# A change to a kernel

A Trainium2 kernel in Tile for eight cores. Each change is traced through the code before it is run; then its result is given, and at the end why.

## The inputs

From the reference program:

~~~python
kernel_name = 'mk_prb_d1_jaxref_r2_1632b0'
~~~

The reference program's inputs, by name, type and shape, before any split over the cores:

~~~text
L0_attn_x: bfloat16 [8, 1024, 512]
L0_attn_wq: bfloat16 [512, 16, 32]
L0_attn_wk: bfloat16 [512, 16, 32]
L0_attn_wv: bfloat16 [512, 16, 32]
L0_attn_wo: bfloat16 [512, 512]
L0_attn_omega: bfloat16 [128, 32]
L0_attn_ln1_g: bfloat16 [512]
L0_attn_ln1_b: bfloat16 [512]
L0_attn_w1: bfloat16 [512, 2048]
L0_attn_b1: bfloat16 [2048]
L0_attn_w2: bfloat16 [2048, 512]
L0_attn_b2: bfloat16 [512]
L0_attn_ln2_g: bfloat16 [512]
L0_attn_ln2_b: bfloat16 [512]
L0_ffn_W_r: bfloat16 [512, 512]
L0_ffn_W_k: bfloat16 [512, 512]
L0_ffn_W_v: bfloat16 [512, 512]
L0_ffn_mu_r: bfloat16 [512]
L0_ffn_mu_k: bfloat16 [512]
~~~

## The kernel

This version passes the check below.

~~~python
import contextlib
import math
import numpy as np
import ml_dtypes
from concourse import bass, mybir
from concourse.libnrt import PhysicalAddress, get_dma_mask_from_physical, logical_to_physical_core_id
BF = mybir.dt.bfloat16
F32 = mybir.dt.float32
ACT = mybir.ActivationFunctionType
ALU = mybir.AluOpType
AX = mybir.AxisListType
S, D, H, K, M, FF = 1024, 512, 16, 32, 128, 2048
NT = S // 128
NC4 = D // 128
KA = K + 1
NARM = 256
def input_shard_spec():
    return {"L0_attn_x": (("core_a", "core_b", "hbm"), None, None)}
def _consts():
    p = np.arange(128)
    ident = np.eye(128)
    sel = np.zeros((128, 4, 128))
    for c in range(4):
        sel[(p % 16) == 4 * c + p // 32, c, :] = 1.0
    return np.concatenate([ident, sel.reshape(128, 512)], axis=1).astype(ml_dtypes.bfloat16)
def kernel(tc, ins, outs):
    nc = tc.nc
    out = outs[0]
    ins = {k: v[tuple(slice(None) for _ in v.shape)] for k, v in ins.items()}
    x = ins["L0_attn_x"]
    cst_d = nc.inline_tensor(_consts(), name="cst_tbl")
    sc = float(K) ** -0.25
    epsq = 1e-6 * math.sqrt(M)
    with (
        tc.tile_pool(name="w", bufs=1) as wp,
        tc.tile_pool(name="a", bufs=1) as ap_,
        tc.tile_pool(name="t", bufs=3) as tp,
        tc.tile_pool(name="sm", bufs=4) as sp,
        tc.tile_pool(name="ps", bufs=1, space=bass.MemoryType.PSUM) as ps,
        contextlib.ExitStack() as exitstack,
    ):
        NB = {"pj": 2, "tr": 1, "pk": 1}
        def bank(name, tag, shape=(128, 512), dt=F32):
            return ps.tile(list(shape), dt, name=name, tag=tag, bufs=NB[tag])
        cur = {}
        def ka(name, shape=(128, 512), dt=F32):
            return cur["pool"].tile(list(shape), dt, name=name, tag="ka", bufs=4)
        def phase(name):
            return tc.tile_pool(name=name, bufs=1, space=bass.MemoryType.PSUM)
        x_sb = ap_.tile([128, NT, D], BF, name="x_sb")
        xr_ = x[0].rearrange("(i p) d -> p i d", p=128)
        cst = wp.tile([128, 640], BF, name="cst")
        jnk = wp.tile([128, 1], F32, name="jnk")
        nc.gpsimd.memset(jnk[:], 1.0)
        mh = wp.tile([128, NT], F32, name="mh")
        nc.gpsimd.memset(mh[:], -0.5)
        nc.gpsimd.tensor_tensor(jnk[:], jnk[:], mh[:, 0:1], ALU.pow)
        wqkv = wp.tile([128, 3, 4, D], BF, name="wqkv", tag="wA")
        wk, wv, wq = wqkv[:, 0], wqkv[:, 1], wqkv[:, 2]
        om_l = wp.tile([128, 4, K], BF, name="om_l")
        vec = wp.tile([32, 128], BF, name="vec")
        f2 = lambda a: a.rearrange("d h k -> d (h k)")
        wap = lambda a: a.rearrange("(a p) n -> p a n", p=128)
        nc.sync.dma_start(out=x_sb[:, 0:1], in_=xr_[:, 0:1])
        nc.scalar.dma_start(out=x_sb[:, 1:2], in_=xr_[:, 1:2])
        nc.sync.dma_start(out=x_sb[:, 2:4], in_=xr_[:, 2:4])
        nc.scalar.dma_start(out=cst[:], in_=cst_d[:, :])
        nc.sync.dma_start(out=x_sb[:, 4:6], in_=xr_[:, 4:6])
        nc.sync.dma_start(out=x_sb[:, 6:8], in_=xr_[:, 6:8])
        nc.scalar.dma_start(out=om_l[:], in_=ins["L0_attn_omega"].unsqueeze(1).to_broadcast([128, 4, K]))
        nc.sync.dma_start(out=wk, in_=wap(f2(ins["L0_attn_wk"])))
        nc.sync.dma_start(out=wv, in_=wap(f2(ins["L0_attn_wv"])))
        nc.sync.dma_start(out=wq, in_=wap(f2(ins["L0_attn_wq"])))
        o = 0
        vec2 = wp.tile([4, 128], BF, name="vec2")
        for nm in ("L0_ffn_mu_r", "L0_ffn_mu_k", "L0_attn_ln1_g", "L0_attn_ln1_b", "L0_attn_b2", "L0_attn_b1"):
            a = ins[nm]
            n = min(a.shape[0] // 128, 12)
            nc.sync.dma_start(out=vec[o:o + n, :], in_=a.rearrange("(a p) -> a p", p=128)[0:n])
            o += n
        nc.sync.dma_start(out=vec2[:], in_=ins["L0_attn_b1"].rearrange("(a p) -> a p", p=128)[12:16])
        r4 = lambda name: tp.tile([128, 4, 512], BF, name=name, tag="r4", bufs=4)
        wk_r, wr_r, wv_r = r4("wk_r"), r4("wr_r"), r4("wv_r")
        for t_, nm in ((wk_r, "W_k"), (wr_r, "W_r"), (wv_r, "W_v")):
            nc.sync.dma_start(out=t_[:], in_=wap(ins["L0_ffn_" + nm]))
        wo = wp.tile([128, 4, D], BF, name="wo")
        nc.sync.dma_start(out=wo[:], in_=wap(ins["L0_attn_wo"]))
        w1 = wp.tile([128, 4, FF], BF, name="w1")
        nc.sync.dma_start(out=w1[:], in_=wap(ins["L0_attn_w1"]))
        g2b = wp.tile([128, D], BF, name="g2b")
        lb2b = wp.tile([128, D], BF, name="lb2b")
        nc.sync.dma_start(out=g2b[:], in_=ins["L0_attn_ln2_g"].partition_broadcast(128))
        nc.sync.dma_start(out=lb2b[:], in_=ins["L0_attn_ln2_b"].partition_broadcast(128))
        ident = cst[:, 0:128]
        sel = cst[:, 128:640].rearrange("p (c m) -> p c m", c=4)
        def rstd_of(mv, n, eps):
            ve = sp.tile([128, n], F32, name="ve", tag=f"ve{n}")
            nc.vector.tensor_scalar(ve[:], mv[:, :, 1], eps, None, ALU.add)
            rs = sp.tile([128, n], F32, name="rs", tag=f"rs{n}")
            nc.gpsimd.tensor_tensor(rs[:], ve[:], mh[:, 0:n], ALU.pow)
            return rs
        xn = ap_.tile([128, NT, D], BF, name="xn")
        xnZ = ap_.tile([128, NC4, S + 2], BF, name="xnZ")
        xnT, xpT = xnZ[:, :, 2:S + 2], xnZ[:, :, 1:S + 1]
        omB = wp.tile([128, 4, 128], BF, name="omB")
        omT = wp.tile([128, 128], BF, name="omT")
        bones = wp.tile([128, 4], BF, name="bones")
        epsw = wp.tile([128, 128], BF, name="epsw")
        vA = ap_.tile([128, NT, H, KA], BF, name="vA", tag="vA")
        nc.gpsimd.memset(omB[:], 0.0)
        nc.gpsimd.memset(bones[:], 0.0)
        nc.gpsimd.memset(epsw[:], epsq)
        nc.gpsimd.memset(xnZ[:, :, 0:2], 0.0)
        for j in range(4):
            nc.gpsimd.memset(bones[32 * j:32 * j + 32, j:j + 1], 1.0)
        nc.gpsimd.memset(vA[:, :, :, K:KA], 1.0)
        omB_ = omB[:].rearrange("p a m -> p (a m)")
        ln = {}
        def ln0_stats(i):
            mv = sp.tile([128, 1, 2], F32, name="mv", tag="mv1")
            st = sp.tile([128, 6], F32, name="st", tag="st")
            nc.vector.bn_stats(st[:], x_sb[:, i])
            nc.vector.bn_aggr(mv[:, 0], st[:])
            ln[i] = mv, rstd_of(mv, 1, 1e-5)
        def ln0_norm(i):
            mv, rs = ln[i]
            nc.vector.tensor_scalar(xn[:, i], x_sb[:, i], mv[:, 0, 0:1], rs[:, 0:1], ALU.subtract, ALU.mult)
            tr = ka("xnt", (128, 4, 128), BF)
            for c in range(4):
                nc.tensor.transpose(tr[:, c], xn[:, i, 128 * c:128 * c + 128], ident)
            nc.scalar.copy(xnT[:, :, 128 * i:128 * i + 128], tr[:])
        def constants():
            tr = bank("omt", "tr", (128, 128), BF)
            nc.tensor.transpose(tr[:], om_l[:].rearrange("p a k -> p (a k)"), ident)
            nc.vector.tensor_copy(omT[:], tr[:])
            for j in range(4):
                nc.vector.tensor_copy(omB[32 * j:32 * j + 32, j, :], omT[32 * j:32 * j + 32, :])
        qT = ap_.tile([128, 4, S], BF, name="qT")
        qsq = ap_.tile([128, NT, 4, 4], F32, name="qsq")
        kS, kT, nsq = {}, {}, {}
        qS = {}
        def proj(w, c, hf, dst, sqd, eng):
            p = bank("proj", "pj")
            t = slice(512 * hf, 512 * hf + 512)
            for kk in range(4):
                nc.tensor.matmul(p[:], w[:, kk, 128 * c:128 * c + 128], xnT[:, kk, t], start=kk == 0, stop=kk == 3)
            if eng is nc.scalar:
                nc.scalar.activation(dst[:, t], p[:], ACT.Copy, scale=sc)
            else:
                nc.vector.tensor_scalar(dst[:, t], p[:], sc, None, ALU.mult)
            nc.gpsimd.tensor_tensor(sqd[:, t], dst[:, t], dst[:, t], ALU.mult)
        def square_sums(src, hf, dst):
            sq = bank("sq", "tr", (128, 4, 4))
            for i in range(4):
                t = 512 * hf + 128 * i
                nc.tensor.matmul(sq[:, i], src[:, t:t + 128], bones[:], start=True, stop=True)
            nc.vector.tensor_scalar(dst, sq[:], -0.5, None, ALU.mult)
        def k_proj(c, hf):
            if hf == 0:
                kT[c] = tp.tile([128, S], BF, name="kT", tag="kT", bufs=2)
                kS[c] = tp.tile([128, S], BF, name="kS", tag="kS", bufs=2)
                nsq[c] = sp.tile([128, NT, 4], F32, name="nsq", tag="nsq")
            proj(wk, c, hf, kT[c], kS[c], nc.scalar)
            square_sums(kS[c], hf, nsq[c][:, 4 * hf:4 * hf + 4])
        def q_proj(c, hf):
            qS = tp.tile([128, S], BF, name="qS", tag="qS", bufs=1)
            proj(wq, c, hf, qT[:, c], qS, nc.vector)
            square_sums(qS, hf, qsq[:, 4 * hf:4 * hf + 4, c])
        def v_proj(i):
            p = bank("vp", "pj")
            for kk in range(4):
                nc.tensor.matmul(p[:], xnT[:, kk, 128 * i:128 * i + 128], wv[:, kk], start=kk == 0, stop=kk == 3)
            if i % 2:
                nc.vector.tensor_copy(vA[:, i, :, 0:K], p[:].rearrange("p (h k) -> p h k", k=K))
            else:
                nc.scalar.copy(vA[:, i, :, 0:K], p[:].rearrange("p (h k) -> p h k", k=K))
            if i == 0:
                nc.gpsimd.tensor_copy(vs[:], vA[:, 0])
            else:
                nc.gpsimd.tensor_tensor(vs[:], vs[:], vA[:, i], ALU.add)
        kv = ap_.tile([128, H, KA], BF, name="kv")
        vs = ap_.tile([128, H, KA], BF, name="vs")
        acc = {}
        def k_step(c, i):
            if i == 0:
                acc[c] = bank("acc", "pk", (128, 4, KA))
            p = ka("k1")[:]
            nc.tensor.matmul(p, kT[c][:, 128 * i:128 * i + 128], omB_, start=True, stop=True)
            nb = sp.tile([128, 4], F32, name="nb", tag="nb")
            nc.vector.reduce_max(nb[:], p.rearrange("p (a m) -> p a m", a=4), axis=AX.X, negate=True)
            nc.vector.tensor_tensor(nb[:], nb[:], nsq[c][:, i], ALU.add)
            e = tp.tile([128, 4, M], BF, name="e", tag="e")
            for j in range(4):
                nc.scalar.activation(e[:, j], p[:, 128 * j:128 * j + 128], ACT.Exp, bias=nb[:, j:j + 1])
            for j in range(4):
                nc.tensor.matmul(acc[c][:, j], e[:, j], vA[:, i, 4 * c + j], start=i == 0 and j == 0, stop=False,
                                 skip_group_check=True)
            if i == NT - 1:
                nc.tensor.matmul(acc[c][:], epsw[:], vs[:, 4 * c:4 * c + 4], start=False, stop=True,
                                 skip_group_check=True)
                nc.vector.tensor_copy(kv[:, 4 * c:4 * c + 4], acc[c][:])
        mxq = ap_.tile([128, NT, 4, 4], F32, name="mxq")
        def q_max(c, i):
            p = ka("q1")[:] if i < 4 else bank("q1", "pj")[:]
            nc.tensor.matmul(p, qT[:, c, 128 * i:128 * i + 128], omB_, start=True, stop=True)
            nc.vector.reduce_max(mxq[:, i, c], p.rearrange("p (a m) -> p a m", a=4), axis=AX.X, negate=True)
        def q_bias(hf):
            i0 = 4 * hf
            nb = sp.tile([128, 4, 16], F32, name="nb16", tag="nb16", bufs=2)
            nc.vector.tensor_tensor(nb[:], qsq[:, i0:i0 + 4].rearrange("p t a b -> p t (a b)"),
                                    mxq[:, i0:i0 + 4].rearrange("p t a b -> p t (a b)"), ALU.add)
            hl = sp.tile([128, 4, 4, 2, 16], BF, name="hl", tag="hl", bufs=2)
            nbb = nb[:].unsqueeze(2).to_broadcast([128, 4, 4, 16])
            nc.vector.tensor_copy(hl[:, :, :, 0], nbb)
            nc.vector.tensor_tensor(hl[:, :, :, 1], nbb, hl[:, :, :, 0], ALU.subtract)
            tr = bank("bTt", "tr", (128, 4, 128), BF)
            for i in range(4):
                nc.tensor.transpose(tr[:, i], hl[:, i].rearrange("p a b c -> p (a b c)"), ident)
            bT = tp.tile([128, 512], BF, name="bT", tag="bT", bufs=2)
            nc.vector.tensor_copy(bT[:], tr[:].rearrange("p a b -> p (a b)"))
            return bT
        def q_exp(hf, eT, bT, c):
            t0 = 512 * hf
            KA4 = cur["pool"].tile([128, 4, 512], F32, name="q2", tag="q2", bufs=1)
            for j in range(4):
                r = slice(32 * j, 32 * j + 32)
                nc.tensor.matmul(KA4[:, j], omT[r, :], qT[r, c, t0:t0 + 512], start=True, stop=False)
            for j in range(4):
                r = slice(32 * j, 32 * j + 32)
                nc.tensor.matmul(KA4[:, j], sel[r, c], bT[r, :], start=False, stop=True)
            nc.scalar.activation(eT[:, 4 * c:4 * c + 4], KA4[:], ACT.Exp)
        def e_tile():
            return tp.tile([128, H, 512], BF, name="eT", tag="big", bufs=2)
        vecT = wp.tile([128, 36], F32, name="vecT")
        muR, muK, g1, b1c, b2c, bff = (vecT[:, 0:4], vecT[:, 4:8], vecT[:, 8:12], vecT[:, 12:16], vecT[:, 16:20],
                                       vecT[:, 20:36])
        def vectors():
            tr = bank("vct", "tr", (128, 36), BF)
            nc.tensor.transpose(tr[:, 0:32], vec[:], ident[0:32, 0:32])
            nc.tensor.transpose(tr[:, 32:36], vec2[:], ident[0:4, 0:4])
            nc.vector.tensor_copy(vecT[:], tr[:])
        aTs, xhs, x1Ts, x1bs = {}, {}, {}, {}
        def at1(ti, eT):
            sl = slice(128 * (ti % 4), 128 * (ti % 4) + 128)
            att = tp.tile([128, H, K], BF, name="att", tag="att", bufs=2)
            for g in range(2):
                nm = ka("nm", (128, 8, KA))
                nc.tensor.matmul(nm[:], epsw[:], kv[:, 8 * g:8 * g + 8], start=True, stop=False,
                                 skip_group_check=True)
                for h in range(8):
                    nc.tensor.matmul(nm[:, h], eT[:, 8 * g + h, sl], kv[:, 8 * g + h], start=False, stop=h == 7,
                                     skip_group_check=True)
                rd = sp.tile([128, 8], F32, name="rd", tag="rd")
                nc.vector.reciprocal(rd[:], nm[:, :, K])
                nc.vector.tensor_tensor(att[:, 8 * g:8 * g + 8], nm[:, :, 0:K],
                                        rd[:].unsqueeze(2).to_broadcast([128, 8, K]), ALU.mult)
            tr = bank("att_t", "tr", (128, 4, 128), BF)
            for c in range(4):
                nc.tensor.transpose(tr[:, c], att[:, 4 * c:4 * c + 4].rearrange("p a b -> p (a b)"), ident)
            aT = tp.tile([128, 4, 128], BF, name="aT", tag="aT", bufs=2)
            nc.vector.tensor_copy(aT[:], tr[:])
            aTs[ti] = aT
        def at2(ti):
            aT = aTs[ti]
            y = bank("wo", "pk")
            nc.tensor.matmul(y[:], ident, xn[:, ti], start=True, stop=False)
            for c in range(4):
                nc.tensor.matmul(y[:], aT[:, c], wo[:, c], start=False, stop=c == 3)
            st = sp.tile([128, 6], F32, name="st", tag="st")
            mv = sp.tile([128, 1, 2], F32, name="mv1", tag="mv1")
            nc.vector.bn_stats(st[:], y[:])
            nc.vector.bn_aggr(mv[:, 0], st[:])
            rs = rstd_of(mv, 1, 1e-6)
            xh = tp.tile([128, D], BF, name="xh", tag="xh", bufs=2)
            nmr = sp.tile([128, 1], F32, name="nmr", tag="nmr")
            nc.vector.scalar_tensor_tensor(nmr[:], mv[:, 0, 0:1], -1.0, rs[:], ALU.mult, ALU.mult)
            nc.scalar.activation(xh[:], y[:], ACT.Identity, bias=nmr[:], scale=rs[:])
            xhs[ti] = xh
        def at3(ti):
            hf = ti // 4
            if ti % 4 == 0:
                x1Ts[hf], x1bs[hf] = r4("x1T"), r4("x1b")
            sl = slice(128 * (ti % 4), 128 * (ti % 4) + 128)
            tr = bank("xh_t", "tr", (128, 4, 128), BF)
            for c in range(4):
                nc.tensor.transpose(tr[:, c], xhs[ti][:, 128 * c:128 * c + 128], ident)
            x1T, x1b = x1Ts[hf], x1bs[hf]
            for c in range(4):
                nc.vector.tensor_scalar(x1T[:, c, sl], tr[:, c], g1[:, c:c + 1], b1c[:, c:c + 1], ALU.mult, ALU.add)
            if ti % 4 == 3:
                for c in range(4):
                    nc.gpsimd.tensor_scalar(x1b[:, c], x1T[:, c], b2c[:, c:c + 1], 0.0, ALU.add, ALU.add)
        gTs = {}
        def f1(hf, f):
            if f == 0:
                gTs[hf] = tp.tile([128, 16, 512], BF, name="gT", tag="big", bufs=2)
            x1T, gT = x1Ts[hf], gTs[hf]
            p = bank("w1", "pj")[:] if hf == 0 else ka("w1")[:]
            for kk in range(4):
                nc.tensor.matmul(p, w1[:, kk, 128 * f:128 * f + 128], x1T[:, kk], start=kk == 0, stop=kk == 3)
            nc.scalar.activation(gT[:, f], p, ACT.Gelu, bias=bff[:, f:f + 1])
        def f2nd(ti, send):
            hf = ti // 4
            gT, x1b = gTs[hf], x1bs[hf]
            sl = slice(128 * (ti % 4), 128 * (ti % 4) + 128)
            y = bank("w2", "pj")
            nc.tensor.matmul(y[:], gT[:, 0, sl], w2[:, 0], start=True, stop=False, skip_group_check=True)
            for c in range(4):
                nc.tensor.matmul(y[:, 128 * c:128 * c + 128], x1b[:, c, sl], ident, start=False, stop=False,
                                 skip_group_check=True)
            for f in range(1, 16):
                nc.tensor.matmul(y[:], gT[:, f, sl], w2[:, f], start=False, stop=f == 15, skip_group_check=True)
            st = sp.tile([128, 6], F32, name="st", tag="st")
            mv = sp.tile([128, 1, 2], F32, name="mv1", tag="mv1")
            nc.vector.bn_stats(st[:], y[:])
            nc.vector.bn_aggr(mv[:, 0], st[:])
            rs = rstd_of(mv, 1, 1e-6)
            z = tp.tile([128, D], BF, name="z", tag="z", bufs=2)
            nc.vector.tensor_scalar(z[:], y[:], mv[:, 0, 0:1], rs[:], ALU.subtract, ALU.mult)
            nc.vector.tensor_tensor(z[:], z[:], g2b[:], ALU.mult)
            send(ti, z)
        F = x_sb
        xrT = ap_.tile([128, 4, S], BF, name="xrT")
        xkT = ap_.tile([128, 4, S], BF, name="xkT")
        WkT = wp.tile([128, 4, D], BF, name="WkT")
        WrT = wp.tile([128, 4, D], BF, name="WrT")
        WvT = wp.tile([128, 4, D], BF, name="WvT")
        kacts = {}
        def w_tr(t, w, hb):
            tr = bank("wT", "pj", (128, 2, 4, 128), BF)
            for c in range(2):
                for dch in range(4):
                    cc = 2 * hb + c
                    nc.tensor.transpose(tr[:, c, dch], w[:, dch, 128 * cc:128 * cc + 128], ident)
            src = tr[:].rearrange("p c d m -> p c (d m)")
            nc.vector.tensor_copy(t[:, 2 * hb:2 * hb + 2], src)
        def mix(c):
            dT = tp.tile([128, S], BF, name="dT", tag="dT", bufs=1)
            nc.gpsimd.tensor_tensor(dT[:], xnT[:, c], xpT[:, c], ALU.subtract)
            nc.vector.scalar_tensor_tensor(xkT[:, c], dT[:], muK[:, c:c + 1], xpT[:, c], ALU.mult, ALU.add)
            nc.vector.scalar_tensor_tensor(xrT[:, c], dT[:], muR[:, c:c + 1], xpT[:, c], ALU.mult, ALU.add)
        def rw_k(hf, dch):
            if not kacts:
                both = ap_.tile([128, 2, 4, 512], BF, name="kact", tag="vA")
                kacts[0], kacts[1] = both[:, 0], both[:, 1]
            p = bank("rk", "pj")
            t0 = 512 * hf
            for kk in range(4):
                nc.tensor.matmul(p[:], WkT[:, kk, 128 * dch:128 * dch + 128], xkT[:, kk, t0:t0 + 512],
                                 start=kk == 0, stop=kk == 3)
            rl = tp.tile([128, 512], BF, name="rl", tag="rl", bufs=2)
            nc.scalar.activation(rl[:], p[:], ACT.Relu, scale=math.sqrt(0.5))
            nc.vector.tensor_tensor(kacts[hf][:, dch], rl[:], rl[:], ALU.mult)
        def rw_o(ti):
            kact = kacts[ti // 4]
            sl = slice(128 * (ti % 4), 128 * (ti % 4) + 128)
            p = bank("rr", "pj")
            for kk in range(4):
                nc.tensor.matmul(p[:], xrT[:, kk, 128 * ti:128 * ti + 128], WrT[:, kk], start=kk == 0, stop=kk == 3)
            th = tp.tile([128, D], BF, name="th", tag="th", bufs=2)
            nc.scalar.activation(th[:], p[:], ACT.Tanh, scale=0.5)
            p = bank("rv", "pj")
            for kk in range(4):
                nc.tensor.matmul(p[:], kact[:, kk, sl], WvT[:, kk], start=kk == 0, stop=kk == 3)
            fo = tp.tile([128, D], BF, name="fo", tag="fo", bufs=2)
            nc.vector.scalar_tensor_tensor(fo[:], th[:], 1.0, p[:], ALU.add, ALU.mult)
            nc.gpsimd.tensor_tensor(fo[:], fo[:], x_sb[:, ti], ALU.add)
            nc.gpsimd.tensor_tensor(F[:, ti], fo[:], lb2b[:], ALU.add)
        land = nc.dram_tensor("land", [8, S, D], BF)
        fin = ap_.tile([128, 4, D], BF, name="fin")
        ENG = mybir.EngineType
        with phase("ph_k") as cur["pool"]:
            with tc.manual_schedule(engines={ENG.PE, ENG.Activation, ENG.DVE, ENG.Pool}):
                for i in range(NT + 1):
                    if i < NT:
                        ln0_stats(i)
                    if i > 0:
                        ln0_norm(i - 1)
                    if i == 5:
                        constants()
                        k_proj(0, 0)
                k_proj(0, 1)
            for i in range(NT):
                v_proj(i)
                k_step(0, i)
                if i in (3, 5):
                    k_proj(1, i // 2 - 1)
            qs = []
            for c in range(4):
                qs += [(q_proj, c, 0)] + [(q_max, c, i) for i in range(4)]
            done = 0
            for c in range(1, 4):
                for i in range(NT):
                    k_step(c, i)
                    if c < 3 and i in (2, 4):
                        k_proj(c + 1, i // 2 - 1)
                    n = len(qs) * (8 * (c - 1) + i + 1) // 24
                    while done < n:
                        f, a, b = qs[done]
                        f(a, b)
                        done += 1
        vectors()
        eT0, eT1 = e_tile(), e_tile()
        with phase("ph_q") as cur["pool"]:
            bT0 = q_bias(0)
            for c in range(4):
                q_exp(0, eT0, bT0, c)
                q_proj(c, 1)
                for i in range(4, 8):
                    q_max(c, i)
                mix(c)
            w2 = wp.tile([128, 16, D], BF, name="w2", tag="wA")
            nc.sync.dma_start(out=w2[:], in_=wap(ins["L0_attn_w2"]))
            bT1 = q_bias(1)
            for t_, w_ in ((WkT, wk_r), (WrT, wr_r), (WvT, wv_r)):
                w_tr(t_, w_, 0)
                w_tr(t_, w_, 1)
            for c in range(4):
                q_exp(1, eT1, bT1, c)
                rw_k(0, c)
        cur["pool"] = exitstack.enter_context(phase("ph_a"))
        for i in range(4):
            at1(i, eT0)
            if i >= 1:
                at2(i - 1)
            if i >= 2:
                at3(i - 2)
            rw_k(1, i)
        at2(3)
        at3(2)
        rw_o(0)
        rw_o(1)
        at3(3)
        rw_o(2)
        rw_o(3)
        for i in range(4, 8):
            at1(i, eT1)
            for f in range(4 * i - 16, 4 * i - 12):
                f1(0, f)
            if i >= 5:
                at2(i - 1)
            if i >= 6:
                at3(i - 2)
        at2(7)
        at3(6)
        at3(7)
        for i in range(4, 8):
            rw_o(i)
        with tc.collective(replica_groups=[list(range(8))], shared_outs=[land[:, :, :]], sems=6) as cc:
            PIECE = {1: (0, 2), 3: (2, 2), 4: (4, 1), 5: (5, 1), 6: (6, 1), 7: (7, 1)}
            order = sorted(PIECE)
            def send(ti, z):
                f_ = fin[:, ti % 4]
                nc.vector.tensor_tensor(f_, z[:], F[:, ti], ALU.add)
                if ti not in PIECE:
                    return
                g = order.index(ti)
                u0, un = PIECE[ti]
                f = fin[:, u0 % 4:u0 % 4 + un]
                rows = slice(128 * u0, 128 * (u0 + un))
                nc.sync.dma_start(out=out[0, rows, :].rearrange("(u p) d -> p u d", p=128), in_=f)
                for arm in tc.SwitchCoreId([mybir.EngineType.Pool, mybir.EngineType.SP], n=NARM):
                    rank = arm.logical % 8
                    if rank == 0:
                        cc.wait_entry_barrier(synchronizes=[])
                        cc.wait_inc(cc.sems[g], 80, acquire=[land[:, rows, :]])
                        nc.sync.dma_start(out=out[1:8, rows, :].rearrange("r s d -> r (s d)"),
                                          in_=land[1:8, rows, :].rearrange("r s d -> r (s d)"))
                        continue
                    dst = logical_to_physical_core_id(arm.logical % 128 - rank, arm.node_id_4, trn_type="TRN2")
                    pa = PhysicalAddress.from_phys(dst)
                    cc.remote_dma(land[rank, rows, :].rearrange("(u p) d -> p u d", p=128), f,
                                  remote_sem=cc.sems[g], pid=pa.pnc, routing_id=pa.rid,
                                  dma_engine_mask=get_dma_mask_from_physical(arm.pa.phys, dst))
            for hf in range(2):
                for f in range(16):
                    f1(hf, f)
                for i in range(4):
                    f2nd(4 * hf + i, send)
~~~

## The check

Each version is built for the chip and then run in the instruction-level simulator with its race detector on. The run must end, and the outputs must be finite and agree with the reference within bounds. A version can fail by a data race, a semaphore race, a deadlock, NaN or inf, wrong values, a read of memory that it has not written, or a refusal by the build. The simulator fills memory that was never written with NaN and refuses most reads of bytes that still belong to an earlier tile. Tile gives a tile its slot at its first write; tiles of one tag take their slots in the order in which the code first writes them, while other ready work may be reordered; a deadlock over slots is found when the kernel is built.

## Change 1, to the kernel above

~~~diff
--- before.py
+++ after.py
@@ -43,8 +43,8 @@
         def bank(name, tag, shape=(128, 512), dt=F32):
             return ps.tile(list(shape), dt, name=name, tag=tag, bufs=NB[tag])
         cur = {}
-        def ka(name, shape=(128, 512), dt=F32):
-            return cur["pool"].tile(list(shape), dt, name=name, tag="ka", bufs=4)
+        def ka(name, shape=(128, 512), dt=F32, tag="ka", n=4):
+            return cur["pool"].tile(list(shape), dt, name=name, tag=tag, bufs=n)
         def phase(name):
             return tc.tile_pool(name=name, bufs=1, space=bass.MemoryType.PSUM)
         x_sb = ap_.tile([128, NT, D], BF, name="x_sb")
@@ -68,8 +68,8 @@
         nc.sync.dma_start(out=x_sb[:, 4:6], in_=xr_[:, 4:6])
         nc.sync.dma_start(out=x_sb[:, 6:8], in_=xr_[:, 6:8])
         nc.scalar.dma_start(out=om_l[:], in_=ins["L0_attn_omega"].unsqueeze(1).to_broadcast([128, 4, K]))
+        nc.sync.dma_start(out=wv, in_=wap(f2(ins["L0_attn_wv"])))
         nc.sync.dma_start(out=wk, in_=wap(f2(ins["L0_attn_wk"])))
-        nc.sync.dma_start(out=wv, in_=wap(f2(ins["L0_attn_wv"])))
         nc.sync.dma_start(out=wq, in_=wap(f2(ins["L0_attn_wq"])))
         o = 0
         vec2 = wp.tile([4, 128], BF, name="vec2")
@@ -125,7 +125,7 @@
         def ln0_norm(i):
             mv, rs = ln[i]
             nc.vector.tensor_scalar(xn[:, i], x_sb[:, i], mv[:, 0, 0:1], rs[:, 0:1], ALU.subtract, ALU.mult)
-            tr = ka("xnt", (128, 4, 128), BF)
+            tr = ka("xnt", (128, 4, 128), BF, "k1", 3)
             for c in range(4):
                 nc.tensor.transpose(tr[:, c], xn[:, i, 128 * c:128 * c + 128], ident)
             nc.scalar.copy(xnT[:, :, 128 * i:128 * i + 128], tr[:])
@@ -139,7 +139,7 @@
         qsq = ap_.tile([128, NT, 4, 4], F32, name="qsq")
         kS, kT, nsq = {}, {}, {}
         qS = {}
-        def proj(w, c, hf, dst, sqd, eng):
+        def proj(w, c, hf, dst, sqd, eng, sq_eng):
             p = bank("proj", "pj")
             t = slice(512 * hf, 512 * hf + 512)
             for kk in range(4):
@@ -148,7 +148,10 @@
                 nc.scalar.activation(dst[:, t], p[:], ACT.Copy, scale=sc)
             else:
                 nc.vector.tensor_scalar(dst[:, t], p[:], sc, None, ALU.mult)
-            nc.gpsimd.tensor_tensor(sqd[:, t], dst[:, t], dst[:, t], ALU.mult)
+            if sq_eng is nc.scalar:
+                nc.scalar.activation(sqd[:, t], p[:], ACT.Square, scale=sc)
+            else:
+                nc.gpsimd.tensor_tensor(sqd[:, t], dst[:, t], dst[:, t], ALU.mult)
         def square_sums(src, hf, dst):
             sq = bank("sq", "tr", (128, 4, 4))
             for i in range(4):
@@ -160,20 +163,20 @@
                 kT[c] = tp.tile([128, S], BF, name="kT", tag="kT", bufs=2)
                 kS[c] = tp.tile([128, S], BF, name="kS", tag="kS", bufs=2)
                 nsq[c] = sp.tile([128, NT, 4], F32, name="nsq", tag="nsq")
-            proj(wk, c, hf, kT[c], kS[c], nc.scalar)
+            proj(wk, c, hf, kT[c], kS[c], nc.scalar, nc.scalar if c == 0 else nc.gpsimd)
+        def k_sq(c, hf):
             square_sums(kS[c], hf, nsq[c][:, 4 * hf:4 * hf + 4])
         def q_proj(c, hf):
-            qS = tp.tile([128, S], BF, name="qS", tag="qS", bufs=1)
-            proj(wq, c, hf, qT[:, c], qS, nc.vector)
-            square_sums(qS, hf, qsq[:, 4 * hf:4 * hf + 4, c])
+            if hf == 0:
+                qS[c] = tp.tile([128, S], BF, name="qS", tag="qS", bufs=2)
+            proj(wq, c, hf, qT[:, c], qS[c], nc.vector, nc.gpsimd)
+        def q_sq(c, hf):
+            square_sums(qS[c], hf, qsq[:, 4 * hf:4 * hf + 4, c])
         def v_proj(i):
             p = bank("vp", "pj")
             for kk in range(4):
                 nc.tensor.matmul(p[:], xnT[:, kk, 128 * i:128 * i + 128], wv[:, kk], start=kk == 0, stop=kk == 3)
-            if i % 2:
-                nc.vector.tensor_copy(vA[:, i, :, 0:K], p[:].rearrange("p (h k) -> p h k", k=K))
-            else:
-                nc.scalar.copy(vA[:, i, :, 0:K], p[:].rearrange("p (h k) -> p h k", k=K))
+            nc.scalar.copy(vA[:, i, :, 0:K], p[:].rearrange("p (h k) -> p h k", k=K))
             if i == 0:
                 nc.gpsimd.tensor_copy(vs[:], vA[:, 0])
             else:
@@ -181,17 +184,24 @@
         kv = ap_.tile([128, H, KA], BF, name="kv")
         vs = ap_.tile([128, H, KA], BF, name="vs")
         acc = {}
-        def k_step(c, i):
-            if i == 0:
-                acc[c] = bank("acc", "pk", (128, 4, KA))
-            p = ka("k1")[:]
-            nc.tensor.matmul(p, kT[c][:, 128 * i:128 * i + 128], omB_, start=True, stop=True)
+        live = {}
+        def k_a(c, i):
+            p = ka("k1", tag="k1", n=3)
+            nc.tensor.matmul(p[:], kT[c][:, 128 * i:128 * i + 128], omB_, start=True, stop=True)
             nb = sp.tile([128, 4], F32, name="nb", tag="nb")
-            nc.vector.reduce_max(nb[:], p.rearrange("p (a m) -> p a m", a=4), axis=AX.X, negate=True)
+            nc.vector.reduce_max(nb[:], p[:].rearrange("p (a m) -> p a m", a=4), axis=AX.X, negate=True)
             nc.vector.tensor_tensor(nb[:], nb[:], nsq[c][:, i], ALU.add)
+            live[c, i] = p, nb
+        def k_b(c, i):
+            p, nb = live[c, i]
             e = tp.tile([128, 4, M], BF, name="e", tag="e")
             for j in range(4):
                 nc.scalar.activation(e[:, j], p[:, 128 * j:128 * j + 128], ACT.Exp, bias=nb[:, j:j + 1])
+            live[c, i] = e
+        def k_c(c, i):
+            e = live.pop((c, i))
+            if i == 0:
+                acc[c] = bank("acc", "pk", (128, 4, KA))
             for j in range(4):
                 nc.tensor.matmul(acc[c][:, j], e[:, j], vA[:, i, 4 * c + j], start=i == 0 and j == 0, stop=False,
                                  skip_group_check=True)
@@ -201,7 +211,7 @@
                 nc.vector.tensor_copy(kv[:, 4 * c:4 * c + 4], acc[c][:])
         mxq = ap_.tile([128, NT, 4, 4], F32, name="mxq")
         def q_max(c, i):
-            p = ka("q1")[:] if i < 4 else bank("q1", "pj")[:]
+            p = ka("q1", tag="q1", n=1)[:] if i < 4 else bank("q1", "pj")[:]
             nc.tensor.matmul(p, qT[:, c, 128 * i:128 * i + 128], omB_, start=True, stop=True)
             nc.vector.reduce_max(mxq[:, i, c], p.rearrange("p (a m) -> p a m", a=4), axis=AX.X, negate=True)
         def q_bias(hf):
@@ -333,12 +343,16 @@
                     cc = 2 * hb + c
                     nc.tensor.transpose(tr[:, c, dch], w[:, dch, 128 * cc:128 * cc + 128], ident)
             src = tr[:].rearrange("p c d m -> p c (d m)")
-            nc.vector.tensor_copy(t[:, 2 * hb:2 * hb + 2], src)
+            nc.scalar.copy(t[:, 2 * hb:2 * hb + 2], src)
         def mix(c):
             dT = tp.tile([128, S], BF, name="dT", tag="dT", bufs=1)
             nc.gpsimd.tensor_tensor(dT[:], xnT[:, c], xpT[:, c], ALU.subtract)
             nc.vector.scalar_tensor_tensor(xkT[:, c], dT[:], muK[:, c:c + 1], xpT[:, c], ALU.mult, ALU.add)
-            nc.vector.scalar_tensor_tensor(xrT[:, c], dT[:], muR[:, c:c + 1], xpT[:, c], ALU.mult, ALU.add)
+            if c < 2:
+                nc.vector.scalar_tensor_tensor(xrT[:, c], dT[:], muR[:, c:c + 1], xpT[:, c], ALU.mult, ALU.add)
+            else:
+                nc.gpsimd.tensor_tensor(xrT[:, c], dT[:], muR[:, c:c + 1].to_broadcast([128, S]), ALU.mult)
+                nc.gpsimd.tensor_tensor(xrT[:, c], xrT[:, c], xpT[:, c], ALU.add)
         def rw_k(hf, dch):
             if not kacts:
                 both = ap_.tile([128, 2, 4, 512], BF, name="kact", tag="vA")
@@ -369,55 +383,76 @@
         land = nc.dram_tensor("land", [8, S, D], BF)
         fin = ap_.tile([128, 4, D], BF, name="fin")
         ENG = mybir.EngineType
-        with phase("ph_k") as cur["pool"]:
-            with tc.manual_schedule(engines={ENG.PE, ENG.Activation, ENG.DVE, ENG.Pool}):
-                for i in range(NT + 1):
-                    if i < NT:
-                        ln0_stats(i)
-                    if i > 0:
-                        ln0_norm(i - 1)
-                    if i == 5:
-                        constants()
-                        k_proj(0, 0)
-                k_proj(0, 1)
-            for i in range(NT):
-                v_proj(i)
-                k_step(0, i)
-                if i in (3, 5):
-                    k_proj(1, i // 2 - 1)
+        with phase("ph_k") as cur["pool"], tc.manual_schedule(
+                engines={ENG.PE, ENG.Activation, ENG.DVE, ENG.Pool}):
+            for i in range(NT + 2):
+                if i < NT:
+                    ln0_stats(i)
+                if 0 < i <= NT:
+                    ln0_norm(i - 1)
+                if i > 1:
+                    v_proj(i - 2)
+                if i == 4:
+                    constants()
+                if i == 6:
+                    k_proj(0, 0)
+                if i == 7:
+                    k_sq(0, 0)
+            k_proj(0, 1)
+            fill = {}
+            for c in range(3):
+                fill[c, 2] = [(k_proj, c + 1, 0)]
+                fill[c, 4] = [(k_proj, c + 1, 1)]
+                fill[c, 6] = [(k_sq, c + 1, 0)]
+                fill[c, 7] = [(k_sq, c + 1, 1)]
+            fill.setdefault((0, 1), []).append((k_sq, 0, 1))
+            fill[0, 6].append((q_proj, 0, 0))
+            fill[0, 7].append((q_proj, 0, 1))
             qs = []
             for c in range(4):
-                qs += [(q_proj, c, 0)] + [(q_max, c, i) for i in range(4)]
+                qs += [(q_max, c, 0), (q_max, c, 1), (q_sq, c, 0), (q_max, c, 2)]
+                if c < 3:
+                    qs += [(q_proj, c + 1, 0), (q_proj, c + 1, 1)]
+                qs += [(q_sq, c, 1), (q_max, c, 3)]
+            steps = [(c, i) for c in range(4) for i in range(NT)]
             done = 0
-            for c in range(1, 4):
-                for i in range(NT):
-                    k_step(c, i)
-                    if c < 3 and i in (2, 4):
-                        k_proj(c + 1, i // 2 - 1)
-                    n = len(qs) * (8 * (c - 1) + i + 1) // 24
-                    while done < n:
-                        f, a, b = qs[done]
-                        f(a, b)
-                        done += 1
+            k_a(*steps[0])
+            k_a(*steps[1])
+            for s_, (c, i) in enumerate(steps):
+                if s_ + 2 < len(steps):
+                    k_a(*steps[s_ + 2])
+                for f, a, b in fill.get((c, i), ()):
+                    f(a, b)
+                n = len(qs) * max(0, s_ - 7) // 24
+                while done < n:
+                    f, a, b = qs[done]
+                    f(a, b)
+                    done += 1
+                k_b(c, i)
+                if s_ > 0:
+                    k_c(*steps[s_ - 1])
+            k_c(3, 7)
         vectors()
         eT0, eT1 = e_tile(), e_tile()
         with phase("ph_q") as cur["pool"]:
             bT0 = q_bias(0)
+            w_tr(WkT, wk_r, 0)
             for c in range(4):
                 q_exp(0, eT0, bT0, c)
-                q_proj(c, 1)
+                mix(c)
                 for i in range(4, 8):
                     q_max(c, i)
-                mix(c)
+            w_tr(WkT, wk_r, 1)
             w2 = wp.tile([128, 16, D], BF, name="w2", tag="wA")
             nc.sync.dma_start(out=w2[:], in_=wap(ins["L0_attn_w2"]))
             bT1 = q_bias(1)
-            for t_, w_ in ((WkT, wk_r), (WrT, wr_r), (WvT, wv_r)):
-                w_tr(t_, w_, 0)
-                w_tr(t_, w_, 1)
             for c in range(4):
                 q_exp(1, eT1, bT1, c)
                 rw_k(0, c)
+                if c < 2:
+                    w_tr(WrT, wr_r, c)
+                else:
+                    w_tr(WvT, wv_r, c - 2)
         cur["pool"] = exitstack.enter_context(phase("ph_a"))
         for i in range(4):
             at1(i, eT0)
~~~

### Trace

1. Hunks in order, facts only.
 - `ka` gains `tag` and `n`.
 - The `wv` load moves ahead of `wk` on the sync queue.
 - `ln0_norm` takes its PSUM tile from tag `k1`, 3 slots.
 - `proj` gains `sq_eng`: the ScalarE arm squares straight from `p`.
 - `k_proj` and `q_proj` lose `square_sums`, which becomes `k_sq` and `q_sq`; `qS` is kept per c, 2 slots.
 - `v_proj` always evacuates on ScalarE.
 - `k_step` splits into `k_a`, `k_b`, `k_c`, with `live` carrying tiles.
 - `q_max` uses tag `q1`, 1 slot, for i < 4.
 - `w_tr` evacuates on ScalarE; `mix` sends c = 2, 3 of `xrT` to GpSimd.
 - The whole `ph_k` phase is under `manual_schedule`, with a `fill` table and a two-step lookahead. `ph_q` is reordered.

2. PSUM banks. In `ph_k`: `pj` 2 + `tr` 1 + `pk` 1 + `k1` 3 + `q1` 1 = 8. `xnt` is 4·128 bf16 = 1 KiB, one bank. In `ph_q`, `q2` is 4·512 fp32 = 8 KiB = 4 banks, plus 4 = 8. `wT` is 2·4·128 bf16 = 2 KiB, one bank. The Trainium skill's PSUM page gives 8 banks of 2 KiB per partition, so the count closes exactly.

3. Operand legality. `nc.scalar.activation(sqd[:, t], p[:], ACT.Square, scale=sc)` computes (sc·p)², which is the needed square; ScalarE may read PSUM. The new GpSimd work in `mix` reads `dT`, `muR`, `xrT` and `xpT`, all SBUF. `muR` is a slice of `vecT`, written by `vectors()` before `ph_q`. `xrT[:, c]` is (dT·muR)+xp in two instructions, the same value with one more bf16 rounding. These close.

4. Prologue. i = 2 calls `v_proj(0)`, reading `xnT` columns 0:128, written by `ln0_norm(0)` at i = 1. i = 4 runs `constants()`. i = 6 runs `k_proj(0, 0)`, reading columns 0:512, filled by norms 0 to 3 at i = 1 to 4. i = 7 runs `k_sq(0, 0)`, writing `nsq[0][:, 0:4]`. i = 9 runs `v_proj(7)`. `k_proj(0, 1)` follows norm 7 from i = 8. No gap here.

5. Slots under in-order engines. Could `k1` with 3 slots block? `k_a(0,0)`, `k_a(0,1)` and, at s_ = 0, `k_a(0,2)` hold three. `k_b(0,0)` comes before `k_a(0,3)` at s_ = 1, so its Exp reads free a slot. `nb` has 4 slots against 3 live; `e` has 3 against 2 live, since `k_c(s-1)` follows `k_b(s)`. `acc[1]` is first written at `k_c(1,0)`, after `k_c(0,7)` copied `acc[0]` out. No cycle over slots.

6. `kT` and `qS`. `kT[2]` is written at (1,2); slot 0's `kT[0]` was last read by `k_a(0,7)` at (0,5). `q_proj(2,0)` comes after `q_sq(0,1)`, so the two `qS` slots suffice. The list `qs` has 4·6 + 3·2 = 30 entries; at s_ = 31, `n` = 30·24/24 = 30, so all run inside `ph_k`. `q_max(0,0)` follows `q_proj(0,0)` at (0,6). All `qsq` and the first half of `mxq` are written before `q_bias(0)`.

7. Who writes `nsq` before `k_a` reads it? The reader is `nc.vector.tensor_tensor(nb[:], nb[:], nsq[c][:, i], ALU.add)`; the writer is now `k_sq` alone. Chunk c = 0 first: `k_a(0,0)` and `k_a(0,1)` follow `k_sq(0,0)`; at s_ = 0 `k_a(0,2)` and at s_ = 1 `k_a(0,3)` still use columns 0:4. `fill[0,1]` then runs `k_sq(0, 1)`, and `k_a(0,4)` comes at s_ = 2. Chunk 0 closes.

8. Chunk c = 1. At s_ = 2, `fill[0,2]` runs `k_proj(1,0)`, which creates `nsq[1]` but no longer writes it. At s_ = 4 comes `k_proj(1,1)`. At s_ = 6, (c,i) = (0,6). The loop body first runs `k_a(*steps[s_ + 2])`, and steps[8] = (1,0). That issues the read of `nsq[1][:, 0]`. Only after it does `for f, a, b in fill.get((c, i), ())` reach `fill[c, 6] = [(k_sq, c + 1, 0)]`, the first write of `nsq[1]`.

9. Can the order be rescued? Dependencies are recorded in the order of tracing, so the read has no earlier writer to wait for; the later `tensor_scalar` into `nsq[1]` can at most be held behind the read. Both are VectorE instructions, and `manual_schedule` names DVE, so program order puts the read first. `nsq` has 4 slots and four tiles, so `nsq[1]` does not even alias old `nsq[0]` bytes. The bytes were never written under any name there. The same happens at (1,6) for chunk 2 and at (2,6) for chunk 3. `k_a(1,1)` at (0,7) follows `k_sq(1,0)` and is sound; only i = 0 of each later chunk is hit.

10. Remaining places. `w2` under tag `wA` waits for readers of `wqkv`; all `wq` reads now lie in `ph_k`. `q_exp(1, ...)` reads `qT` columns 512:1024, written in `ph_k` by `q_proj(c,1)`. `WkT` is completed by `w_tr(WkT, wk_r, 1)` before `rw_k`; `WrT` and `WvT` are filled before `rw_o`. Nothing in the collective is altered, so its counts of 80 stay as they were.

11. Weighing. One fault is certain on every schedule: `k_a(1,0)` reads `nsq[1]` one call before `k_sq(1,0)` first writes it. If executed, it would bring NaN into the Exp bias, but the unwritten read itself is met first. A tile read before its first write has no slot either, so the build may object earlier, possibly as a stall; the cause remains the unwritten read. The forecast is a failure by reading memory that was never written.

Verdict before the run: it reads memory that it has not written, or goes out of bounds (chance of passing: 3 in 100).

### Result

The version read memory that it had not written, or went out of bounds.

~~~text
concourse.bass_interp.WorkerFailure: Worker process crashed during simulation: 1 (exit code 1), 2 (exit code 1), 3 (exit code 1), 4 (exit code 1), 5 (exit code 1), 6 (exit code 1), 7 (exit code 1), 8 (exit code 1)
Worker 1 raised RuntimeError: Attempt to read data for sbuf tensor nsq_438 (id: 84) accessed memory that's uninitialized
(The other workers' errors are in this exception's `raised`, and on stderr.)
~~~

## Trying a fix

Step 8 of the trace found it: the uninitialized `nsq_438` is an `nsq` tile, and the recounted early read is `k_a(1, 0)` at (0, 6), before `k_sq(1, 0)` in `fill[c, 6]`. The write must come one step earlier, for all three later chunks.

~~~diff
--- before.py
+++ after.py
@@ -404,8 +404,8 @@
                 fill[c, 2] = [(k_proj, c + 1, 0)]
                 fill[c, 4] = [(k_proj, c + 1, 1)]
-                fill[c, 6] = [(k_sq, c + 1, 0)]
+                fill[c, 5] = [(k_sq, c + 1, 0)]
                 fill[c, 7] = [(k_sq, c + 1, 1)]
             fill.setdefault((0, 1), []).append((k_sq, 0, 1))
-            fill[0, 6].append((q_proj, 0, 0))
+            fill[0, 6] = [(q_proj, 0, 0)]
             fill[0, 7].append((q_proj, 0, 1))
             qs = []
~~~

`k_sq(c + 1, 0)` now runs at (c, 5), after `k_proj(c + 1, 0)` at (c, 2) and before `k_a(c + 1, 0)` at (c, 6). The second half is written at (c, 7), before its first read at (c + 1, 2). Key (0, 6) is now assigned, since nothing else creates it. Slot counts stay the same. The remaining risk is a hidden fault in the new `mix` arm or the manual schedule; the traced order shows none. Chance of passing: 86 in 100.

The patched version passed the check.

The run confirms that the patched order has no read of unwritten memory left; the patched version was not run on a chip. The patch cures the fault and gives up no part of the change. "The write must come one step earlier" is too strong: the fill loop could instead stand before `k_a(*steps[s_ + 2])`, with `k_sq` still at (c, 6); that order was not run. The hunks were tested only together, so none is proven alone.

## Why change 1 failed

The deciding rule comes from the code and the message: a read traced before any write has no producer to wait for, so neither Tile nor the engine order can supply one.

In the passing kernel `square_sums` stood inside `k_proj`, which ran for the next chunk after i = 3 and 5 (chunk 1) or i = 2 and 4 (chunks 2 and 3), ahead of `k_step(c, 0)`.

By the code a chip would be harmed: `nb`, the Exp bias, would take whatever bytes lay there (not run).

The trace in hindsight. Step 8 decided it, with step 9 ruling out a rescue by the schedule. The faulty reads fall at s_ = 6, 14 and 22.

The first result settles the open doubt of step 11, whether the build would object or stall first: the build went through and the simulator refused the read. The objection from the build that step 11 held possible did not come. The trace named no second fault, and the patched version, which passed, showed none.

To carry over. When a producer is split out of a helper and its consumer is issued several steps ahead, compute, for the first read of each part that the producer writes separately (here each half of each chunk's `nsq`), the step of the consumer and of the producer, including their order within one loop body.
